# A change to a kernel

A Trainium2 kernel in Tile for eight cores. Each change is traced through the code before it is run; then its result is given, and at the end why.

## The inputs

From the reference program:

~~~python
kernel_name = 'mk_hybrid_d1_jaxref_r8_749510'
~~~

The reference program's inputs, by name, type and shape, before any split over the cores:

~~~text
L0_attn_a_h: bfloat16 [8, 512, 128]
L0_attn_a_Wl: bfloat16 [128, 128]
L0_attn_a_Wr: bfloat16 [128, 128]
L0_attn_a_att_l: bfloat16 [1, 16]
L0_attn_a_att_r: bfloat16 [1, 16]
L0_attn_a_Wf: bfloat16 [128, 128]
L0_attn_a_ln_gamma: bfloat16 [128]
L0_attn_a_ln_beta: bfloat16 [128]
L0_attn_b_Wq: bfloat16 [128, 128]
L0_attn_b_Wk: bfloat16 [128, 128]
L0_attn_b_Wv: bfloat16 [128, 128]
L0_attn_b_Wo: bfloat16 [128, 128]
L0_attn_b_bo: bfloat16 [128]
L0_ffn_router_w: bfloat16 [8, 128]
L0_ffn_w1: bfloat16 [8, 128, 512]
L0_ffn_w2: bfloat16 [8, 512, 128]
~~~

## The kernel

This version passes the check below.

~~~python
import numpy as np
import concourse.bass as bass
from concourse import mybir
F32 = mybir.dt.float32
BF16 = mybir.dt.bfloat16
U32 = mybir.dt.uint32
I32 = mybir.dt.int32
ACT = mybir.ActivationFunctionType
ALU = mybir.AluOpType
AX = mybir.AxisListType
P = 128
EPS = 1e-5
SHIFT, LO, TINY, BIG = 50.0, 1e-30, 1e-37, 1e30
BOUND = ((SHIFT + 81.0) / (128.0 * 8.0 ** -0.5)) ** 8
def input_shard_spec():
    return {"L0_attn_a_h": (("core_a", "core_b", "hbm"), None, None)}
def _consts():
    import ml_dtypes
    bf = ml_dtypes.bfloat16
    p = np.arange(P)
    ident = np.eye(P)
    upper = (p[:, None] < p[None, :]).astype(np.float32)
    incl = upper + ident
    ones = np.ones((P, P))
    block = (p[:, None] // 16 == p[None, :] // 16).astype(np.float32)
    rep16 = (p[:, None] == p[None, :] % 16).astype(np.float32)
    diag = (p[:, None] <= p[None, :]).astype(np.float32)
    off = (p[:, None] > p[None, :]).astype(np.float32)
    sel = (((p[:, None] // 8) % 4) == np.arange(4)[None, :]).astype(np.float32)
    thr = np.broadcast_to(1024.0 * np.arange(9)[None, :], (P, 9))
    iota = np.broadcast_to(np.arange(8.0)[None, :], (P, 8))
    a1 = np.concatenate([ident, block, ones, rep16], 1).astype(bf)
    head = (p[:, None] // 8 == p[None, :] // 8).astype(np.float32)
    a2 = np.concatenate([head, upper, incl, diag, off, -30000.0 * (1 - diag), -30000.0 * (1 - off)], 1).astype(bf)
    f = np.concatenate([sel, thr, iota, np.full((P, 1), EPS), np.ones((P, 1)), ident], 1).astype(np.float32)
    dim = 8
    inv = 1.0 / 10000.0 ** (np.arange(0, dim, 2, dtype=np.float32) / dim)
    fr = np.arange(512, dtype=np.float32)[:, None] * inv[None, :].astype(np.float32)
    emb = np.concatenate([fr, fr], -1)
    cos, sin = np.cos(emb).T, np.sin(emb).T
    sgn = np.where(np.arange(8) < 4, -1.0, 1.0)[:, None]
    cosT = np.tile(cos, (16, 1))
    sinT = np.tile(sin * sgn, (16, 1))
    sc = 8.0 ** -0.5
    cs = np.concatenate([cosT * sc, sinT * sc, cosT, sinT], 1).astype(bf)
    r, e = np.arange(64) // 8, np.arange(64) % 8
    base = np.stack([(e[:, None] < np.arange(8)) | ((e[:, None] == np.arange(8)) & (r[:, None] < k)) for k in range(8)])
    return a1, a2, f, cs, base.astype(np.float32)
def kernel(tc, ins, outs):
    nc = tc.nc
    out = outs[0]
    x_d = ins["L0_attn_a_h"]
    consts = _consts()
    a1_d, a2_d, f_d, cs_d, base_d = (nc.inline_tensor(v, name=f"c_{i}") for i, v in enumerate(consts))
    with (
        tc.sbuf_pool(name="cst", bufs=1) as cst,
        tc.sbuf_pool(name="wk", bufs=2) as wk,
        tc.sbuf_pool(name="hp", bufs=10) as hp,
        tc.psum_pool(name="pb", bufs=2) as pb,
        tc.psum_pool(name="py", bufs=2) as py,
        tc.psum_pool(name="ps", bufs=2) as ps,
    ):
        uid = [0]
        def nm(s):
            uid[0] += 1
            return f"{s}_{uid[0]}"
        def C(shape, dt, name):
            return cst.tile(shape, dt, name=nm(name))
        def B(shape, dt, name):
            return pb.tile(shape, dt, name=nm(name), tag="b")
        def Y(shape, dt, name):
            return py.tile(shape, dt, name=nm(name), tag="y")
        def S(shape, dt, name):
            return ps.tile(shape, dt, name=nm(name), tag="s")
        def load(eng, shape, src, name, dt=BF16):
            t = C(shape, dt, name)
            eng.dma_start(out=t[:], in_=src)
            return t
        nc.scalar.preload_act_table_set("natural_log_exp_and_others")
        x_sb = C([P, 4, P], BF16, "x_sb")
        nc.sync.dma_start(out=x_sb[:].rearrange("p (a b) d -> p a b d", b=2), in_=x_d[0].rearrange("(a p b) d -> p a b d", a=2, b=2))
        wr_raw = load(nc.scalar, [P, P], ins["L0_attn_a_Wr"][:, :], "wr_raw")
        ca = load(nc.sync, [P, 4 * P], a1_d[:, :], "ca")
        ident, block, ones, rep16 = (ca[:, i * P:(i + 1) * P] for i in range(4))
        att16 = load(nc.scalar, [16, 1], ins["L0_attn_a_att_r"][:, :].rearrange("o d -> d o"), "att16")
        wf_raw = load(nc.sync, [P, P], ins["L0_attn_a_Wf"][:, :], "wf_raw")
        cf = load(nc.sync, [P, consts[2].shape[1]], f_d[:, :], "cf", F32)
        sel4, thr, iota, one1 = cf[:, 0:4], cf[:, 4:13], cf[:, 13:21], cf[:, 22:23]
        identf = cf[:, 23:23 + P]
        epsc = C([P, 1], F32, "epsc")
        nc.vector.memset(epsc[:], EPS)
        rw_raw = load(nc.sync, [8, P], ins["L0_ffn_router_w"][:, :], "rw_raw")
        gam = load(nc.sync, [P, P], ins["L0_attn_a_ln_gamma"][:].unsqueeze(0).to_broadcast([P, P]), "gam")
        bet = load(nc.sync, [P, P], ins["L0_attn_a_ln_beta"][:].unsqueeze(0).to_broadcast([P, P]), "bet")
        wq_raw, wk_raw, wv_raw, wo_raw = (load(nc.sync, [P, P], ins["L0_attn_b_" + k][:, :], k) for k in ("Wq", "Wk", "Wv", "Wo"))
        ca2 = load(nc.sync, [P, 7 * P], a2_d[:, :], "ca2")
        w1 = C([P, 8, 512], BF16, "w1")
        w2 = C([P, 8, 4, P], BF16, "w2")
        for n, c in enumerate((0, 4)):
            nc.sync.dma_start(out=w1[:, c:c + 4], in_=ins["L0_ffn_w1"][c:c + 4].rearrange("e d f -> d e f"))
            nc.sync.dma_start(out=w2[:, c:c + 4], in_=ins["L0_ffn_w2"][c:c + 4].rearrange("e (p j) d -> p e j d", j=4))
        head, upper, incl = (ca2[:, i * P:(i + 1) * P] for i in range(3))
        masks, bars = ca2[:, 3 * P:5 * P], ca2[:, 5 * P:7 * P]
        cs = load(nc.sync, [P, 4, 512], cs_d[:, :].rearrange("p (a t) -> p a t", a=4), "cs")
        bo = load(nc.gpsimd, [P, P], ins["L0_attn_b_bo"][:].unsqueeze(0).to_broadcast([P, P]), "bo")
        pid = nc.gpsimd.partition_id()
        before = load(nc.gpsimd, [64, 8], base_d[bass.ds(pid, 1), :, :].rearrange("o p e -> (o p) e"), "before", F32)
        def H(t, a):
            return t[:, 2 * a:2 * a + 2]
        def stats(src, a0, n, mv, by_act=False):
            st = wk.tile([P, 4, 6], F32, name=nm("st"), tag="st")
            for t in range(n):
                nc.vector.bn_stats(st[:, t, :], src[:, a0 + t, :])
            for t in range(n):
                nc.vector.bn_aggr(mv[:, a0 + t, :], st[:, t, :])
            v = mv[:, a0:a0 + n, 1]
            if by_act:
                ln = wk.tile([P, n], F32, name=nm("ln"), tag="ln")
                nc.scalar.activation(ln[:], v, ACT.Ln, bias=epsc[:])
                return nc.scalar.activation(v, ln[:], ACT.Exp, scale=-0.5)
            w = wk.tile([P, n], F32, name=nm("nw_w"), tag="nw_w")
            a = wk.tile([P, n], F32, name=nm("nw_a"), tag="nw_a")
            r = wk.tile([P, n], F32, name=nm("nw_r"), tag="nw_r")
            nc.vector.tensor_scalar(w[:], v, EPS, -0.5, op0=ALU.add, op1=ALU.mult)
            nc.vector.tensor_scalar(r[:].bitcast(I32), w[:].bitcast(I32), -0.5, float(0x5F3759DF - 2**22 - 2**30), op0=ALU.mult, op1=ALU.add)
            for it in range(2):
                for t in range(n):
                    c = slice(t, t + 1)
                    nc.vector.scalar_tensor_tensor(a[:, c], r[:, c], r[:, c], w[:, c], op0=ALU.mult, op1=ALU.mult)
                for t in range(n):
                    c = slice(t, t + 1)
                    nc.vector.scalar_tensor_tensor(v[:, c] if it else r[:, c], a[:, c], 1.5, r[:, c], op0=ALU.add, op1=ALU.mult)
        def normalize(dst, src, mv, a0, n):
            for t in range(a0, a0 + n):
                last = nc.vector.tensor_scalar(dst[:, t, :], src[:, t, :], mv[:, t, 0:1], mv[:, t, 1:2], op0=ALU.subtract, op1=ALU.mult)
            return last
        def transposed(src, name):
            pt = S([P, P], BF16, "pt")
            nc.tensor.transpose(pt[:], src[:], ident)
            w = C([P, P], BF16, name)
            nc.scalar.copy(w[:], pt[:])
            return w
        mv0 = C([P, 4, 2], F32, "mv0")
        stats(x_sb, 0, 4, mv0, by_act=True)
        hn = C([P, 4, P], BF16, "hn")
        normalize(hn, x_sb, mv0, 0, 4)
        WrT = transposed(wr_raw, "WrT")
        attp = S([P, 1], F32, "attp")
        nc.tensor.matmul(attp[:], rep16[0:16, :], att16[:], start=True, stop=True)
        attf = C([P, 1], F32, "attf")
        nc.scalar.copy(attf[:], attp[:])
        Afull = C([P, P], BF16, "Afull")
        nc.scalar.activation(Afull[:], block, ACT.Copy, scale=attf[:, 0:1])
        gp = S([P, P], F32, "gp")
        nc.tensor.matmul(gp[:], wr_raw[:], Afull[:], start=True, stop=True)
        G01 = C([P, P], BF16, "G01")
        nc.scalar.activation(G01[:], gp[:], ACT.Copy, scale=0.01)
        WfT = transposed(wf_raw, "WfT")
        pt = Y([P, 512], BF16, "ptT")
        for t in range(4):
            nc.tensor.transpose(pt[:, t * P:(t + 1) * P], hn[:, t, :], ident)
        hnT = C([P, 512], BF16, "hnT")
        nc.vector.tensor_copy(hnT[:], pt[:])
        frT = Y([P, 512], F32, "frT")
        nc.tensor.matmul(frT[:], WrT[:], hnT[:], start=True, stop=True)
        lk = C([P, 512], BF16, "lk")
        nc.scalar.activation(lk[:], frT[:], ACT.Relu, scale=0.99)
        srT = S([P, 512], F32, "srT")
        nc.tensor.matmul(srT[:], G01[:], hnT[:], start=True, stop=False)
        scored = nc.tensor.matmul(srT[:], Afull[:], lk[:], start=False, stop=True)
        nmax = C([P, 1], F32, "nmax")
        nc.vector.tensor_reduce(nmax[:], srT[:], axis=AX.X, op=ALU.max, negate=True)
        pa = C([P, 512], F32, "pa")
        la = C([P, 1], F32, "la")
        nc.scalar.activation(pa[:], srT[:], ACT.Exp, bias=nmax[:], accum_out=la[:])
        scr = C([P, 512], F32, "scr")
        ctx = C([P, 1], F32, "ctx")
        nc.vector.scalar_tensor_tensor(scr[:], pa[:], 1.0, frT[:], op0=ALU.mult, op1=ALU.mult, accum_out=ctx[:])
        rl = C([P, 1], F32, "rl")
        nc.vector.reciprocal(rl[:], la[:])
        c32 = C([P, 1], F32, "c32")
        chi, clo = C([P, 1], BF16, "chi"), C([P, 1], BF16, "clo")
        nc.vector.tensor_scalar(c32[:], ctx[:], rl[:, 0:1], None, op0=ALU.mult)
        nc.vector.tensor_scalar(chi[:], ctx[:], rl[:, 0:1], None, op0=ALU.mult)
        nc.vector.tensor_tensor(clo[:], c32[:], chi[:], op=ALU.subtract)
        okp = C([P, 1], F32, "okp")
        def rotated(w):
            r = C([P, P], BF16, "rot")
            wv, rv = (t[:].rearrange("p (h u i) -> p h u i", u=2, i=4) for t in (w, r))
            nc.gpsimd.tensor_copy(rv[:, :, 0, :], wv[:, :, 1, :])
            nc.gpsimd.tensor_copy(rv[:, :, 1, :], wv[:, :, 0, :])
            return r
        ws = {}
        g, G = C([P, 2, P], F32, "g"), C([P, 2, P], BF16, "G")
        f = C([P, 2], F32, "f")
        def b_weights():
            for k, raw in (("q", wq_raw), ("ku", wk_raw), ("v", wv_raw), ("o", wo_raw)):
                ws[k] = transposed(raw, "w" + k)
            ws["qr"] = rotated(ws["q"])
            gp = S([P, 2, P], F32, "gp")
            for n, k in enumerate(("q", "ku")):
                nc.tensor.matmul(gp[:, n, :], ws[k][:], ws[k][:], start=True, stop=True)
            nc.scalar.copy(g[:], gp[:])
            nc.gpsimd.tensor_scalar(G[:], g[:], 1e4, -1e4, op0=ALU.min, op1=ALU.max)
            nc.gpsimd.tensor_tensor(G[:], G[:], head.unsqueeze(1).to_broadcast([P, 2, P]), op=ALU.mult)
        def b_norms():
            g2p = S([P, 2, P], F32, "g2p")
            for n in range(2):
                nc.tensor.matmul(g2p[:, n, :], G[:, n, :], G[:, n, :], start=True, stop=True)
            for n in range(2):
                nc.scalar.activation(g[:, n, :], g2p[:, n, :], ACT.Square, accum_out=f[:, n:n + 1])
        def b_bound():
            fb = C([P, 2], BF16, "fb")
            nc.gpsimd.tensor_copy(fb[:], f[:])
            fh_ = S([P, 2], F32, "fhead")
            nc.tensor.matmul(fh_[:], head, fb[:], start=True, stop=True)
            nc.scalar.copy(f[:], fh_[:])
            nc.gpsimd.tensor_scalar(okp[:], f[:, 0:1], f[:, 1:2], BOUND, op0=ALU.mult, op1=ALU.is_le)
        def b_key_weights():
            wk_ok = C([P, P], BF16, "wk_ok")
            nc.gpsimd.tensor_scalar(wk_ok[:], wk_raw[:], okp[:, 0:1], None, op0=ALU.mult)
            ws["k"] = transposed(wk_ok, "wk")
            ws["kr"] = rotated(ws["k"])
        with tc.issue_after(scored.ins):
            b_weights()
        fh = Y([P, P], F32, "fh")
        nc.tensor.matmul(fh[:], chi[:].to_broadcast([P, P]), WfT[:], start=True, stop=False)
        nc.tensor.matmul(fh[:], clo[:].to_broadcast([P, P]), WfT[:], start=False, stop=True)
        xb = C([P, 4, P], F32, "xb")
        nc.gpsimd.tensor_tensor(xb[:], x_sb[:], bet[:].unsqueeze(1).to_broadcast([P, 4, P]), op=ALU.add)
        y = C([P, 4, P], F32, "y")
        z = C([P, 4, P], F32, "z")
        x1 = C([P, 4, P], F32, "x1")
        mv1 = C([P, 4, 2], F32, "mv1")
        def attn_a_y(a):
            for t in (2 * a, 2 * a + 1):
                nc.vector.scalar_tensor_tensor(y[:, t, :], x_sb[:, t, :], mv0[:, t, 1:2], fh[:], op0=ALU.mult, op1=ALU.add)
        def attn_a_tail(a, by_act):
            stats(y, 2 * a, 2, mv1, by_act)
            for t in (2 * a, 2 * a + 1):
                nc.vector.scalar_tensor_tensor(z[:, t, :], y[:, t, :], mv1[:, t, 0:1], gam[:], op0=ALU.subtract, op1=ALU.mult)
            for t in (2 * a, 2 * a + 1):
                nc.vector.scalar_tensor_tensor(x1[:, t, :], z[:, t, :], mv1[:, t, 1:2], xb[:, t, :], op0=ALU.mult, op1=ALU.add)
        rsum = C([8, 1], F32, "rsum")
        rwc = C([8, P], F32, "rwc")
        rwT = C([P, 8], F32, "rwT")
        def router_weights():
            nc.vector.tensor_reduce(rsum[:], rw_raw[:], axis=AX.X, op=ALU.add)
            nc.vector.tensor_scalar(rsum[:], rsum[:], 1.0 / P, None, op0=ALU.mult)
            nc.vector.tensor_scalar(rwc[:], rw_raw[:], rsum[:, 0:1], None, op0=ALU.subtract)
            ptr = S([P, 8], F32, "ptr")
            nc.tensor.transpose(ptr[:], rwc[:], identf[0:8, 0:8])
            nc.vector.tensor_copy(rwT[:], ptr[:])
        def warm(n, after):
            w = B([P, 4, 256], F32, "warm")
            with tc.issue_after(after.ins):
                for i in range(n):
                    nc.tensor.matmul(w[:, i % 4, :], ident, ca[:, 0:256], start=True, stop=True)
        class Moe:
            def __init__(self, x_in, dst):
                self.x_in, self.dst = x_in, dst
                self.mv = C([P, 4, 2], F32, "mv")
                self.xn = C([P, 4, P], BF16, "xn")
                self.xTf = C([P, 4, P], F32, "xTf")
                self.xnT = C([P, 4, P], BF16, "xnT")
                self.top = C([P, 4, 8], F32, "top")
                self.idx = C([P, 4, 8], U32, "idx")
                self.mk = C([P, 4, 2, 8], BF16, "mk")
                self.M = C([P, 4, 8], BF16, "M")
                self.ybf = C([P, 2, 8, 2, P], BF16, "ybf")
                self.D = C([P, 4, 8, P], BF16, "D")
                self.cw = C([P, 4, 8], F32, "cw")
                self.cwb = C([P, 4, 8], BF16, "cwb")
                self.sum = C([P, 4, P], F32, "sum")
            def prep(self, a, by_act=False, fill=False):
                pf = S([P, 2, P], F32, "pf")
                for b in range(2):
                    t_ = nc.tensor.transpose(pf[:, b, :], self.x_in[:, 2 * a + b, :], identf)
                self.rstd = stats(self.x_in, 2 * a, 2, self.mv, by_act)
                if fill:
                    warm(8, t_)
                normalize(self.xn, self.x_in, self.mv, 2 * a, 2)
                pt = S([P, 2, P], BF16, "ptx")
                for b in range(2):
                    t_ = nc.tensor.transpose(pt[:, b, :], self.xn[:, 2 * a + b, :], ident)
                if fill:
                    warm(2, t_)
                nc.vector.tensor_copy(H(self.xnT, a), pt[:])
                nc.vector.tensor_copy(H(self.xTf, a), pf[:])
            def route(self, a):
                lg = S([P, 2, 8], F32, "lg")
                for b in range(2):
                    nc.tensor.matmul(lg[:, b, :], self.xTf[:, 2 * a + b, :], rwT[:], start=True, stop=True)
                for b in range(2):
                    nc.vector.max(self.top[:, 2 * a + b, :], lg[:, b, :])
                for b in range(2):
                    nc.vector.max_index(self.idx[:, 2 * a + b, :], self.top[:, 2 * a + b, :], lg[:, b, :])
                mk = H(self.mk, a)
                nc.vector.tensor_tensor(mk, H(self.idx, a)[:, :, 0:2].unsqueeze(3).to_broadcast([P, 2, 2, 8]),
                                        iota.unsqueeze(1).unsqueeze(1).to_broadcast([P, 2, 2, 8]), op=ALU.is_equal)
                nc.vector.tensor_tensor(H(self.M, a), mk[:, :, 0, :], mk[:, :, 1, :], op=ALU.add)
            def counts(self, ok=None):
                n = P + (2 if ok is not None else 0)
                M = self.M
                cp = S([8, n], F32, "cp")
                for t in range(4):
                    nc.tensor.matmul(cp[:, 0:P], M[:, t, :], ones, start=t == 0, stop=t == 3, skip_group_check=True)
                if ok is not None:
                    nc.tensor.matmul(cp[:, P:n], ones[:, 0:8], ok, start=True, stop=True, skip_group_check=True)
                cnt = C([8, n], F32, "cnt")
                nc.vector.tensor_copy(cnt[:], cp[:])
                allc = C([64, n], F32, "allc")
                with tc.collective(replica_groups=[list(range(8))], shared_outs=[allc[:]], sems=1) as cc:
                    (recv,) = cc.sems
                    inc = cc.remote_dma_broadcast_einops(allc[:], cnt[:], remote_sem=recv, repeat="R p f -> S (R p) f")
                    cc.wait_inc(recv, inc, acquire=[allc[:]])
                rk = S([P, 2, 2, 8], F32, "rk")
                Mv = M[:].rearrange("p (a b) e -> p a b e", b=2)
                def mm(o, l, r, **kw):
                    nc.tensor.matmul(o, l, r, skip_group_check=True, **kw)
                mm(rk[:], upper, Mv[:, :, 1:2, :].to_broadcast([P, 2, 2, 8]), start=True, stop=False)
                mm(rk[:, :, 0, :], upper, Mv[:, :, 0, :], start=False, stop=False)
                mm(rk[:, :, 1, :], incl, Mv[:, :, 0, :], start=False, stop=False)
                for b in range(2):
                    mm(rk[:, 1, :, :], ones, Mv[:, 0, b:b + 1, :].to_broadcast([P, 2, 8]), start=False, stop=False)
                top, wt = self.top, C([P, 4, 2], F32, "wt")
                nc.vector.tensor_tensor(wt[:, :, 0], top[:, :, 0], top[:, :, 1], op=ALU.subtract)
                nc.vector.tensor_tensor(wt[:, :, 0], wt[:, :, 0], self.mv[:, :, 1], op=ALU.mult)
                nc.scalar.activation(wt[:, :, 0], wt[:, :, 0], ACT.Tanh, scale=0.5)
                nc.vector.tensor_scalar(wt[:, :, 1], wt[:, :, 0], -0.5, 0.5, op0=ALU.mult, op1=ALU.add)
                nc.vector.tensor_scalar(wt[:, :, 0], wt[:, :, 0], 0.5, 0.5, op0=ALU.mult, op1=ALU.add)
                mm(rk[:], allc[:, 0:P], before[:].unsqueeze(1).unsqueeze(1).to_broadcast([64, 2, 2, 8]), start=False, stop=True)
                rk4 = rk[:].rearrange("p a b e -> p (a b) e")
                mkr = C([P, 4, 2, 8], F32, "mkr")
                nc.vector.tensor_tensor(mkr[:], self.mk[:], rk4.unsqueeze(2).to_broadcast([P, 4, 2, 8]), op=ALU.mult)
                pos = C([P, 8], F32, "pos")
                nc.vector.tensor_reduce(pos[:], mkr[:].rearrange("p t k e -> p (t k) e"), axis=AX.X, op=ALU.add)
                ge = C([P, 8, 9], F32, "ge")
                nc.vector.tensor_tensor(ge[:], pos[:].unsqueeze(2).to_broadcast([P, 8, 9]), thr.unsqueeze(1).to_broadcast([P, 8, 9]), op=ALU.is_ge)
                oh = C([P, 8, 8], F32, "oh")
                nc.vector.tensor_tensor(oh[:], ge[:, :, 0:8], ge[:, :, 1:9], op=ALU.subtract)
                nc.vector.tensor_tensor(oh[:], oh[:], wt[:].rearrange("p t k -> p (t k)").unsqueeze(2).to_broadcast([P, 8, 8]), op=ALU.mult)
                ohv = oh[:].rearrange("p (t k) c -> p t k c", k=2)
                nc.vector.tensor_tensor(self.cw[:], ohv[:, :, 0, :], ohv[:, :, 1, :], op=ALU.add)
                nc.vector.tensor_copy(self.cwb[:], self.cw[:])
                return allc
            def up(self, a, c):
                hps = B([P, 4, 256], F32, "hps")
                for j in range(4):
                    nc.tensor.matmul(hps[:, j, :], w1[:, c, j::4], H(self.xnT, a).rearrange("p b q -> p (b q)"), start=True, stop=True)
                ht = hp.tile([P, 4, 2, P], BF16, name=nm("ht"), tag="ht")
                self.last = nc.scalar.activation(ht[:].rearrange("p j b q -> p (j b q)"), hps[:].rearrange("p j q -> p (j q)"), ACT.Gelu)
                return ht
            def down(self, a, c, ht, keep, pool):
                if c >= keep:
                    yp = Y([P, 2, P], F32, "yd")
                else:
                    if c % 2 == 0:
                        self.yp = Y([P, 2, 2, P], F32, "yp")
                    yp = self.yp[:, c % 2]
                for b in range(2):
                    for j in range(4):
                        nc.tensor.matmul(yp[:, b, :], ht[:, j, b, :], w2[:, c, j, :], start=j == 0, stop=j == 3)
                d, s = H(self.dst, a), H(self.sum, a)
                if c >= keep:
                    for b in range(2):
                        nc.vector.scalar_tensor_tensor(d[:, b, :] if c == 7 else s[:, b, :], yp[:, b, :], self.cw[:, 2 * a + b, c:c + 1],
                                                       s[:, b, :], op0=ALU.mult, op1=ALU.add)
                elif c % 2:
                    nc.scalar.copy(self.ybf[:, a, c - 1:c + 1], self.yp[:])
                if c == keep - 1:
                    self.gather(a, keep, d if keep == 8 else s, pool)
            def gather(self, a, n, d, pool):
                D = H(self.D, a)
                for b, lo, hi, eng in pool:
                    eng.tensor_tensor(D[:, b, lo:hi], ident.unsqueeze(1).to_broadcast([P, hi - lo, P]),
                                      self.cwb[:, 2 * a + b, lo:hi].unsqueeze(2).to_broadcast([P, hi - lo, P]), op=ALU.mult)
                acc = S([P, 2, P], F32, "acc")
                for b in range(2):
                    for c in range(n):
                        nc.tensor.matmul(acc[:, b, :], D[:, b, c, :], self.ybf[:, a, c, b, :], start=c == 0, stop=c == n - 1)
                nc.vector.tensor_tensor(d, acc[:], H(self.x_in, a), op=ALU.add)
            def work(self, a, keep, pool):
                return [(lambda c=c: self.up(a, c), lambda ht, c=c: self.down(a, c, ht, keep, pool)) for c in range(8)]
        x2 = C([P, 4, P], F32, "x2")
        xq = C([P, 4, P], BF16, "xq")
        xqT = C([P, 512], BF16, "xqT")
        qk = C([P, 2, 512], BF16, "qk")
        k4 = C([P, 4, 512], BF16, "k4")
        va = C([P, 4, 16, 9], BF16, "va")
        nc.gpsimd.memset(va[:], 1.0)
        shift = C([P, 1], F32, "shift")
        nc.gpsimd.memset(shift[:], -SHIFT)
        tiny = C([1, P], BF16, "tiny")
        nc.gpsimd.memset(tiny[:], TINY)
        sums = C([1, 32, 9], BF16, "sums")
        nc.gpsimd.memset(sums[:], 0.0)
        nc.gpsimd.memset(sums[:, :, 8], 1.0)
        x2b = C([P, 4, P], F32, "x2b")
        mv2 = C([P, 4, 2], F32, "mv2")
        okb = C([P, 2], F32, "okb")
        okh = C([P, 2], BF16, "okh")
        ready = [None]
        def b_qk(a, wk_, wkr_):
            sl = slice(256 * a, 256 * a + 256)
            pa_ = S([P, 2, 256], F32, "qk_a")
            nc.tensor.matmul(pa_[:, 0, :], ws["q"][:], xqT[:, sl], start=True, stop=True)
            nc.tensor.matmul(pa_[:, 1, :], wk_[:], xqT[:, sl], start=True, stop=True)
            t1 = wk.tile([P, 2, 256], BF16, name=nm("t1"), tag="t1")
            nc.vector.tensor_tensor(t1[:], pa_[:], cs[:, 0:4:2, sl], op=ALU.mult)
            pr_ = S([P, 2, 256], F32, "qk_r")
            nc.tensor.matmul(pr_[:, 0, :], ws["qr"][:], xqT[:, sl], start=True, stop=True)
            nc.tensor.matmul(pr_[:, 1, :], wkr_[:], xqT[:, sl], start=True, stop=True)
            t2 = wk.tile([P, 2, 256], BF16, name=nm("t2"), tag="t2")
            nc.vector.tensor_tensor(t2[:], pr_[:], cs[:, 1:4:2, sl], op=ALU.mult)
            nc.vector.tensor_tensor(qk[:, :, sl], t1[:], t2[:], op=ALU.add)
            for i in range(4):
                ready[0] = nc.vector.tensor_scalar(k4[:, i, sl], qk[:, 1, sl], sel4[:, i:i + 1], None, op0=ALU.mult)
        def b_prep(a, by_act=False):
            stats(x2, 2 * a, 2, mv2, by_act)
            normalize(xq, x2, mv2, 2 * a, 2)
            nc.gpsimd.tensor_tensor(H(x2b, a), H(x2, a), bo[:].unsqueeze(1).to_broadcast([P, 2, P]), op=ALU.add)
            pt = S([P, 2, P], BF16, "ptq")
            for b in range(2):
                nc.tensor.transpose(pt[:, b, :], xq[:, 2 * a + b, :], ident)
            sl = slice(256 * a, 256 * a + 256)
            nc.vector.tensor_copy(xqT[:, sl].rearrange("p (q b) -> p b q", b=2), pt[:])
            b_qk(a, ws["k"], ws["kr"])
            vp = S([P, 2, P], F32, "vp")
            for n in range(2):
                nc.tensor.matmul(vp[:, n, :], xqT[:, (2 * a + n) * P:(2 * a + n + 1) * P], ws["v"][:], start=True, stop=True)
            nc.vector.tensor_copy(va[:, 2 * a:2 * a + 2, :, 0:8], vp[:].rearrange("p n (h d) -> p n h d", d=8))
        def new_op():
            op = Y([P, 2, 16, 9], F32, "op")
            nc.tensor.matmul(op[:].rearrange("p n h d -> p (n h d)"), tiny[:], sums[:].rearrange("o h d -> o (h d)"), start=True, stop=False, skip_group_check=True)
            return op
        def b_attend(a, on_pe):
            op = new_op()
            blocks = [(0, 0, 256), (1, 128, 128)] if a == 0 else [(1, 256, 128), (2, 256, 256), (3, 384, 128)]
            units = []
            for j, q0, nq in blocks:
                per = 512 // nq
                banks = [(j, q0, nq, g, range(i, i + per)) for i in range(0, 4, per) for g in range(4)]
                units += [banks[n:n + 2] for n in range(0, len(banks), 2)]
            last = [None]
            def scores(u):
                sp = B([P, 2, 512], F32, "sp")
                j, q0, nq = u[0][:3]
                m0 = q0 - j * P
                barred = units.index(u) in on_pe
                if barred:
                    for b in range(2):
                        nc.tensor.matmul(sp[:, b, :], ident, bars[:, m0:m0 + nq].unsqueeze(1).to_broadcast([P, 512 // nq, nq]),
                                         start=True, stop=False, skip_group_check=True)
                for n in range(len(u[0][4])):
                    for b, (j, q0, nq, g, hs) in enumerate(u):
                        gs = slice(32 * g, 32 * g + 32)
                        nc.tensor.matmul(sp[:, b, n * nq:(n + 1) * nq], k4[gs, hs[n], j * P:(j + 1) * P], qk[gs, 0, q0:q0 + nq],
                                         start=not barred, stop=True, tile_position=(32 * g, 0), skip_group_check=barred)
                pr = hp.tile([P, 2, 512], BF16, name=nm("pr"), tag="ht")
                last[0] = nc.scalar.activation(pr[:].rearrange("p a q -> p (a q)"), sp[:].rearrange("p a q -> p (a q)"), ACT.Exp, bias=shift[:])
                if barred:
                    return pr
                prv = pr[:].rearrange("p a (n q) -> p (a n) q", q=nq)
                with tc.issue_after(ready[0].ins):
                    nc.vector.tensor_tensor(prv, prv, masks[:, m0:m0 + nq].unsqueeze(1).to_broadcast([P, 1024 // nq, nq]), op=ALU.mult)
                return pr
            def values(u, pr):
                for b, (j, q0, nq, g, hs) in enumerate(u):
                    for n, i in enumerate(hs):
                        for q in range(0, nq, P):
                            qb = (q0 + q) // P - 2 * a
                            h = 4 * g + i
                            nc.tensor.matmul(op[:, qb, h, :], pr[:, b, n * nq + q:n * nq + q + P], va[:, j, h, :],
                                             start=False, stop=True, skip_group_check=True)
            stream([(lambda u=u: scores(u), lambda pr, u=u: values(u, pr)) for u in units])
            return op, last[0]
        def b_attend_safe(a):
            op = new_op()
            neg = C([P, 2, P], F32, "neg")
            nc.vector.tensor_scalar(neg[:, 0, :], upper, BIG, -BIG, op0=ALU.mult, op1=ALU.add)
            nc.vector.tensor_scalar(neg[:, 1, :], upper, -BIG, None, op0=ALU.mult)
            for qb in (2 * a, 2 * a + 1):
                k0 = 1 if qb == 0 else 0
                blocks = range(k0, 2)
                for g in range(4):
                    gs = slice(32 * g, 32 * g + 32)
                    sp = B([P, 4, 2, P], F32, "sps")
                    for i in range(4):
                        nc.tensor.matmul(sp[:, i, k0:2, :], qk[gs, 0, qb * P:(qb + 1) * P], k4[gs, i, (qb - 1 + k0) * P:(qb + 1) * P],
                                         start=True, stop=True, tile_position=(32 * g, 0))
                    sm = wk.tile([P, 4, 2, P], F32, name=nm("sm"), tag="sm")
                    nc.vector.tensor_tensor(sm[:, :, k0:2, :], sp[:, :, k0:2, :], neg[:, k0:2, :].unsqueeze(1).to_broadcast([P, 4, 2 - k0, P]), op=ALU.add)
                    mx = wk.tile([P, 4], F32, name=nm("mx"), tag="mx")
                    nc.vector.tensor_reduce(mx[:], sm[:, :, k0:2, :], axis=AX.XY, op=ALU.max, negate=True)
                    pr = hp.tile([P, 4, 2, P], BF16, name=nm("prs"), tag="ht")
                    pt = S([P, 4, 2, P], BF16, "pts")
                    for i in range(4):
                        nc.scalar.activation(pr[:, i, k0:2, :], sm[:, i, k0:2, :], ACT.Exp, bias=mx[:, i:i + 1])
                        for kb in blocks:
                            nc.tensor.transpose(pt[:, i, kb, :], pr[:, i, kb, :], ident)
                    pk = hp.tile([P, 4, 2, P], BF16, name=nm("pks"), tag="ht")
                    nc.vector.tensor_copy(pk[:, :, k0:2, :], pt[:, :, k0:2, :])
                    for i in range(4):
                        for kb in blocks:
                            h = 4 * g + i
                            nc.tensor.matmul(op[:, qb - 2 * a, h, :], pk[:, i, kb, :], va[:, qb - 1 + kb, h, :],
                                             start=False, stop=True, skip_group_check=True)
            return op
        def b_out(a, op, x3, watch):
            rl2 = wk.tile([P, 2, 16], F32, name=nm("rl2"), tag="rl2")
            nc.vector.reciprocal(rl2[:], op[:, :, :, 8])
            ob = wk.tile([P, 2, P], BF16, name=nm("ob"), tag="ob")
            nc.vector.tensor_tensor(ob[:].rearrange("p n (h d) -> p n h d", d=8), op[:, :, :, 0:8], rl2[:].unsqueeze(3).to_broadcast([P, 2, 16, 8]), op=ALU.mult)
            if watch:
                t = wk.tile([P, 2, 16], F32, name=nm("okt"), tag="okt")
                nc.vector.scalar_tensor_tensor(t[:], op[:, :, :, 8], LO, ones[:, 0:32].rearrange("p (n h) -> p n h", n=2), op0=ALU.is_ge, op1=ALU.mult,
                                               accum_out=okb[:, a:a + 1])
                nc.vector.tensor_tensor(okh[:, a:a + 1], okb[:, a:a + 1], okp[:], op=ALU.mult)
            pt = S([P, 2, P], BF16, "pto")
            for n in range(2):
                nc.tensor.transpose(pt[:, n, :], ob[:, n, :], ident)
            obT = wk.tile([P, 256], BF16, name=nm("obT"), tag="obT")
            nc.vector.tensor_copy(obT[:], pt[:].rearrange("p n q -> p (n q)"))
            pp = S([P, 2, P], F32, "pp")
            for b in range(2):
                nc.tensor.matmul(pp[:, b, :], obT[:, b::2], ws["o"][:], start=True, stop=True)
            nc.vector.tensor_tensor(H(x3, a), pp[:], H(x2b, a), op=ALU.add)
        def stream(work, lag=2):
            held = []
            for first, second in work:
                held.append((second, first()))
                if len(held) > lag:
                    f, r = held.pop(0)
                    f(r)
            for f, r in held:
                f(r)
        def store(x4, a):
            every = C([P, 8, 256], BF16, "every")
            with tc.collective(replica_groups=[list(range(8))], shared_outs=[every[:]], sems=1) as cc:
                (recv,) = cc.sems
                inc = cc.remote_dma_broadcast_einops(every[:], H(x4, a).rearrange("p t d -> p (t d)"), remote_sem=recv, repeat="R p f -> S p R f")
                cc.wait_inc(recv, inc, acquire=[every[:]])
            ov = out[:, :, :].rearrange("r (a p b) d -> a p r (b d)", a=2, b=2)[a]
            nc.sync.dma_start(out=ov[:, 0:4], in_=every[:, 0:4, :])
            nc.scalar.dma_start(out=ov[:, 4:8], in_=every[:, 4:8, :])
        m1 = Moe(x1, x2)
        router_weights()
        attn_a_y(0)
        attn_a_tail(0, True)
        m1.prep(0, True, True)
        with tc.issue_after(m1.rstd.ins):
            nc.scalar.preload_act_table_set("gelu_and_others")
            b_norms()
            attn_a_y(1)
            attn_a_tail(1, False)
            m1.prep(1)
            m1.route(0)
            m1.route(1)
            m1.counts()
            b_bound()
            b_key_weights()
            first = ((0, 0, 8, nc.vector), (1, 0, 6, nc.gpsimd), (1, 6, 8, nc.vector))
            stream(m1.work(0, 8, first))
            b_prep(0)
            stream(m1.work(1, 6, ((0, 0, 6, nc.gpsimd), (1, 0, 6, nc.gpsimd))), 1)
        with tc.issue_after(m1.last.ins):
            nc.scalar.preload_act_table_set("natural_log_exp_and_others")
            b_prep(1)
        x3 = C([P, 4, P], F32, "x3")
        x4 = C([P, 4, P], BF16, "x4")
        m2 = Moe(x3, x4)
        with tc.issue_after(m1.last.ins):
            op0, _ = b_attend(0, (0, 1, 2, 3, 4, 5))
            b_out(0, op0, x3, True)
            m2.prep(0, True)
            m2.rstd0 = m2.rstd
            m2.route(0)
            op1, last = b_attend(1, ())
        b_out(1, op1, x3, True)
        m2.prep(1)
        m2.route(1)
        with tc.issue_after(last.ins), tc.issue_after(m2.rstd0.ins):
            nc.scalar.preload_act_table_set("gelu_and_others")
            allc = m2.counts(okh[:])
            fp = S([1, 2], F32, "fp")
            nc.tensor.matmul(fp[:], one1[0:64, :], allc[:, P:P + 2], start=True, stop=True)
            fs = C([1, 1], F32, "fs")
            fl = C([1, 1], I32, "fl")
            nc.vector.tensor_reduce(fs[:], fp[:], axis=AX.X, op=ALU.add)
            nc.vector.tensor_scalar(fl[:], fs[:], 2.0 * 64 * 32 * P - 0.5, None, op0=ALU.is_lt)
            flag = nc.values_load(fl[0:1, 0:1], min_val=0, max_val=1)
            stream(m2.work(0, 8, first))
            store(x4, 0)
            stream(m2.work(1, 6, ((0, 0, 6, nc.vector), (1, 0, 6, nc.gpsimd))), 1)
            store(x4, 1)
        with tc.If(flag > 0):
            x3s = C([P, 4, P], F32, "x3s")
            x4s = C([P, 4, P], BF16, "x4s")
            m3 = Moe(x3s, x4s)
            kur = rotated(ws["ku"])
            for a in range(2):
                b_qk(a, ws["ku"], kur)
                b_out(a, b_attend_safe(a), x3s, False)
                m3.prep(a)
                m3.route(a)
            m3.counts()
            for a in range(2):
                stream(m3.work(a, 8, first))
                store(x4s, a)
~~~

## The check

Each version is built for the chip and then run in the instruction-level simulator with its race detector on. The run must end, and the outputs must be finite and agree with the reference within bounds. A version can fail by a data race, a semaphore race, a deadlock, NaN or inf, wrong values, a read of memory that it has not written, or a refusal by the build. The simulator fills memory that was never written with NaN and refuses most reads of bytes that still belong to an earlier tile. Tile gives a tile its slot at its first write; tiles of one tag take their slots in the order in which the code first writes them, while other ready work may be reordered; a deadlock over slots is found when the kernel is built.

## Change 1, to the kernel above

~~~diff
--- before.py
+++ after.py
@@ -183,23 +183,28 @@
         nc.vector.tensor_scalar(c32[:], ctx[:], rl[:, 0:1], None, op0=ALU.mult)
         nc.vector.tensor_scalar(chi[:], ctx[:], rl[:, 0:1], None, op0=ALU.mult)
         nc.vector.tensor_tensor(clo[:], c32[:], chi[:], op=ALU.subtract)
-        okp = C([P, 1], F32, "okp")
+        okp, selok = C([P, 1], F32, "okp"), C([P, 4], F32, "selok")
         def rotated(w):
             r = C([P, P], BF16, "rot")
-            wv, rv = (t[:].rearrange("p (h u i) -> p h u i", u=2, i=4) for t in (w, r))
+            wv, rv = (t.rearrange("p (h u i) -> p h u i", u=2, i=4) for t in (w, r[:]))
             nc.gpsimd.tensor_copy(rv[:, :, 0, :], wv[:, :, 1, :])
             nc.gpsimd.tensor_copy(rv[:, :, 1, :], wv[:, :, 0, :])
-            return r
+            return r[:]
         ws = {}
         g, G = C([P, 2, P], F32, "g"), C([P, 2, P], BF16, "G")
         f = C([P, 2], F32, "f")
         def b_weights():
-            for k, raw in (("q", wq_raw), ("ku", wk_raw), ("v", wv_raw), ("o", wo_raw)):
-                ws[k] = transposed(raw, "w" + k)
-            ws["qr"] = rotated(ws["q"])
+            pt = S([P, 4, P], BF16, "ptw")
+            wT = C([P, 4, P], BF16, "wT")
+            for n, (k, raw) in enumerate((("q", wq_raw), ("k", wk_raw), ("v", wv_raw), ("o", wo_raw))):
+                nc.tensor.transpose(pt[:, n, :], raw[:], ident)
+                ws[k] = wT[:, n, :]
+            nc.scalar.copy(wT[:], pt[:])
+            for k in "qk":
+                ws[k + "r"] = rotated(ws[k])
             gp = S([P, 2, P], F32, "gp")
-            for n, k in enumerate(("q", "ku")):
-                nc.tensor.matmul(gp[:, n, :], ws[k][:], ws[k][:], start=True, stop=True)
+            for n, k in enumerate(("q", "k")):
+                nc.tensor.matmul(gp[:, n, :], ws[k], ws[k], start=True, stop=True)
             nc.scalar.copy(g[:], gp[:])
             nc.gpsimd.tensor_scalar(G[:], g[:], 1e4, -1e4, op0=ALU.min, op1=ALU.max)
             nc.gpsimd.tensor_tensor(G[:], G[:], head.unsqueeze(1).to_broadcast([P, 2, P]), op=ALU.mult)
@@ -216,11 +221,7 @@
             nc.tensor.matmul(fh_[:], head, fb[:], start=True, stop=True)
             nc.scalar.copy(f[:], fh_[:])
             nc.gpsimd.tensor_scalar(okp[:], f[:, 0:1], f[:, 1:2], BOUND, op0=ALU.mult, op1=ALU.is_le)
-        def b_key_weights():
-            wk_ok = C([P, P], BF16, "wk_ok")
-            nc.gpsimd.tensor_scalar(wk_ok[:], wk_raw[:], okp[:, 0:1], None, op0=ALU.mult)
-            ws["k"] = transposed(wk_ok, "wk")
-            ws["kr"] = rotated(ws["k"])
+            nc.gpsimd.tensor_scalar(selok[:], sel4, okp[:, 0:1], None, op0=ALU.mult)
         with tc.issue_after(scored.ins):
             b_weights()
         fh = Y([P, P], F32, "fh")
@@ -272,13 +273,15 @@
                 self.cw = C([P, 4, 8], F32, "cw")
                 self.cwb = C([P, 4, 8], BF16, "cwb")
                 self.sum = C([P, 4, P], F32, "sum")
-            def prep(self, a, by_act=False, fill=False):
+            def lead(self, a, by_act=False, fill=False):
                 pf = S([P, 2, P], F32, "pf")
                 for b in range(2):
                     t_ = nc.tensor.transpose(pf[:, b, :], self.x_in[:, 2 * a + b, :], identf)
-                self.rstd = stats(self.x_in, 2 * a, 2, self.mv, by_act)
+                (nc.scalar.copy if by_act else nc.vector.tensor_copy)(H(self.xTf, a), pf[:])
                 if fill:
                     warm(8, t_)
+            def prep(self, a, by_act=False, fill=False):
+                self.rstd = stats(self.x_in, 2 * a, 2, self.mv, by_act)
                 normalize(self.xn, self.x_in, self.mv, 2 * a, 2)
                 pt = S([P, 2, P], BF16, "ptx")
                 for b in range(2):
@@ -286,7 +289,6 @@
                 if fill:
                     warm(2, t_)
                 nc.vector.tensor_copy(H(self.xnT, a), pt[:])
-                nc.vector.tensor_copy(H(self.xTf, a), pf[:])
             def route(self, a):
                 lg = S([P, 2, 8], F32, "lg")
                 for b in range(2):
@@ -401,21 +403,21 @@
         okb = C([P, 2], F32, "okb")
         okh = C([P, 2], BF16, "okh")
         ready = [None]
-        def b_qk(a, wk_, wkr_):
+        def b_qk(a, sel):
             sl = slice(256 * a, 256 * a + 256)
             pa_ = S([P, 2, 256], F32, "qk_a")
-            nc.tensor.matmul(pa_[:, 0, :], ws["q"][:], xqT[:, sl], start=True, stop=True)
-            nc.tensor.matmul(pa_[:, 1, :], wk_[:], xqT[:, sl], start=True, stop=True)
+            nc.tensor.matmul(pa_[:, 0, :], ws["q"], xqT[:, sl], start=True, stop=True)
+            nc.tensor.matmul(pa_[:, 1, :], ws["k"], xqT[:, sl], start=True, stop=True)
             t1 = wk.tile([P, 2, 256], BF16, name=nm("t1"), tag="t1")
             nc.vector.tensor_tensor(t1[:], pa_[:], cs[:, 0:4:2, sl], op=ALU.mult)
             pr_ = S([P, 2, 256], F32, "qk_r")
-            nc.tensor.matmul(pr_[:, 0, :], ws["qr"][:], xqT[:, sl], start=True, stop=True)
-            nc.tensor.matmul(pr_[:, 1, :], wkr_[:], xqT[:, sl], start=True, stop=True)
+            nc.tensor.matmul(pr_[:, 0, :], ws["qr"], xqT[:, sl], start=True, stop=True)
+            nc.tensor.matmul(pr_[:, 1, :], ws["kr"], xqT[:, sl], start=True, stop=True)
             t2 = wk.tile([P, 2, 256], BF16, name=nm("t2"), tag="t2")
             nc.vector.tensor_tensor(t2[:], pr_[:], cs[:, 1:4:2, sl], op=ALU.mult)
             nc.vector.tensor_tensor(qk[:, :, sl], t1[:], t2[:], op=ALU.add)
             for i in range(4):
-                ready[0] = nc.vector.tensor_scalar(k4[:, i, sl], qk[:, 1, sl], sel4[:, i:i + 1], None, op0=ALU.mult)
+                ready[0] = nc.vector.tensor_scalar(k4[:, i, sl], qk[:, 1, sl], sel[:, i:i + 1], None, op0=ALU.mult)
         def b_prep(a, by_act=False):
             stats(x2, 2 * a, 2, mv2, by_act)
             normalize(xq, x2, mv2, 2 * a, 2)
@@ -425,10 +427,10 @@
                 nc.tensor.transpose(pt[:, b, :], xq[:, 2 * a + b, :], ident)
             sl = slice(256 * a, 256 * a + 256)
             nc.vector.tensor_copy(xqT[:, sl].rearrange("p (q b) -> p b q", b=2), pt[:])
-            b_qk(a, ws["k"], ws["kr"])
+            b_qk(a, selok)
             vp = S([P, 2, P], F32, "vp")
             for n in range(2):
-                nc.tensor.matmul(vp[:, n, :], xqT[:, (2 * a + n) * P:(2 * a + n + 1) * P], ws["v"][:], start=True, stop=True)
+                nc.tensor.matmul(vp[:, n, :], xqT[:, (2 * a + n) * P:(2 * a + n + 1) * P], ws["v"], start=True, stop=True)
             nc.vector.tensor_copy(va[:, 2 * a:2 * a + 2, :, 0:8], vp[:].rearrange("p n (h d) -> p n h d", d=8))
         def new_op():
             op = Y([P, 2, 16, 9], F32, "op")
@@ -524,7 +526,7 @@
             nc.vector.tensor_copy(obT[:], pt[:].rearrange("p n q -> p (n q)"))
             pp = S([P, 2, P], F32, "pp")
             for b in range(2):
-                nc.tensor.matmul(pp[:, b, :], obT[:, b::2], ws["o"][:], start=True, stop=True)
+                nc.tensor.matmul(pp[:, b, :], obT[:, b::2], ws["o"], start=True, stop=True)
             nc.vector.tensor_tensor(H(x3, a), pp[:], H(x2b, a), op=ALU.add)
         def stream(work, lag=2):
             held = []
@@ -548,22 +550,24 @@
         router_weights()
         attn_a_y(0)
         attn_a_tail(0, True)
+        m1.lead(0, True, True)
         m1.prep(0, True, True)
         with tc.issue_after(m1.rstd.ins):
             nc.scalar.preload_act_table_set("gelu_and_others")
             b_norms()
             attn_a_y(1)
             attn_a_tail(1, False)
-            m1.prep(1)
+            m1.lead(1)
             m1.route(0)
             m1.route(1)
             m1.counts()
+            m1.prep(1)
             b_bound()
-            b_key_weights()
             first = ((0, 0, 8, nc.vector), (1, 0, 6, nc.gpsimd), (1, 6, 8, nc.vector))
-            stream(m1.work(0, 8, first))
-            b_prep(0)
-            stream(m1.work(1, 6, ((0, 0, 6, nc.gpsimd), (1, 0, 6, nc.gpsimd))), 1)
+            work = m1.work(0, 6, ((0, 0, 6, nc.vector), (1, 0, 6, nc.gpsimd)))
+            last = m1.work(1, 4, ((0, 0, 4, nc.gpsimd), (1, 0, 4, nc.gpsimd)))
+            work += last[:2] + [(lambda: b_prep(0), lambda r: None)] + last[2:]
+            stream(work)
         with tc.issue_after(m1.last.ins):
             nc.scalar.preload_act_table_set("natural_log_exp_and_others")
             b_prep(1)
@@ -573,16 +577,18 @@
         with tc.issue_after(m1.last.ins):
             op0, _ = b_attend(0, (0, 1, 2, 3, 4, 5))
             b_out(0, op0, x3, True)
+            m2.lead(0)
             m2.prep(0, True)
             m2.rstd0 = m2.rstd
             m2.route(0)
             op1, last = b_attend(1, ())
         b_out(1, op1, x3, True)
-        m2.prep(1)
+        m2.lead(1)
         m2.route(1)
         with tc.issue_after(last.ins), tc.issue_after(m2.rstd0.ins):
             nc.scalar.preload_act_table_set("gelu_and_others")
             allc = m2.counts(okh[:])
+            m2.prep(1)
             fp = S([1, 2], F32, "fp")
             nc.tensor.matmul(fp[:], one1[0:64, :], allc[:, P:P + 2], start=True, stop=True)
             fs = C([1, 1], F32, "fs")
@@ -598,10 +604,10 @@
             x3s = C([P, 4, P], F32, "x3s")
             x4s = C([P, 4, P], BF16, "x4s")
             m3 = Moe(x3s, x4s)
-            kur = rotated(ws["ku"])
             for a in range(2):
-                b_qk(a, ws["ku"], kur)
+                b_qk(a, sel4)
                 b_out(a, b_attend_safe(a), x3s, False)
+                m3.lead(a)
                 m3.prep(a)
                 m3.route(a)
             m3.counts()
~~~

### Trace

1. Hunks in order.
- `okp` gains a companion `selok` [128, 4]. `rotated` takes and returns access patterns.
- `b_weights` transposes four weights into one PSUM tile `ptw` (tag "s"), copies it once to `wT`, and builds `qr` and `kr` there.
- `b_key_weights` goes. `b_bound` ends by writing `selok` on GpSimd.
- `Moe.prep` splits. `lead` holds the fp32 transposes, the `xTf` copy and the first `warm`. `prep` holds `stats`, `normalize`, the bf16 transposes and the `xnT` copy.
- `b_qk` takes `sel`. `ws` entries lose their `[:]`.
- `m1`: `lead(0)`, `prep(0)`, `lead(1)`, `route(0)`, `route(1)`, `counts()`, then `prep(1)`. The two halves' streams are joined with `b_prep(0)` inside, and the keeps become 6 and 4.
- `m2`: `lead(1)`, `route(1)`, `counts`, then `prep(1)`. `m3`: `lead`, `prep` and `route` for each half, then `counts`.

2. `ptw` is [128, 4, 128] bf16, which is 4·128·2 = 1024 bytes, inside one 2 KiB bank. Four transposes write disjoint 256-byte column ranges. Nothing accumulates there, and the PSUM page of the Trainium skill allows several transposes packed in one bank on that ground. `nc.scalar.copy(wT[:], pt[:])` reads all four after they are written. `ws[k] = wT[:, n, :]` is only an access pattern taken early; its first read, in `rotated`, stands after the copy. This closes.

3. Do the operands of `rotated` and `selok` suit GpSimd? `wT`, `r`, `sel4`, `okp` and `selok` are all in SBUF, so no PSUM operand reaches that engine. `selok` is written at the end of `b_bound`, and `b_prep(0)` comes later in the code. Scaling the selector by a 0 or 1 per partition zeroes whole k rows when a head fails the bound. `okp` is constant within a head through the `head` matmul, and `rotated` stays inside a head, so the zero lands on the same rows as zeroed weights would give. The fallback passes `sel4`, unscaled. This closes.

4. Does `xTf` have its data before `route`? `lead` writes `H(self.xTf, a)` from `pf`, by ScalarE for `m1` half 0 and by VectorE otherwise. Both engines may read PSUM. `route(a)` reads `self.xTf[:, 2 * a + b, :]`, and for each half `lead(a)` precedes it in all three users. `route` writes `top`, `idx`, `mk` and `M` and takes nothing from `mv` or `xn`. This closes on the `lead` calls.

5. What does `counts` read that `prep` writes? Its reads are `M`, `mk`, `top`, `before`, `thr`, and this one:
`nc.vector.tensor_tensor(wt[:, :, 0], wt[:, :, 0], self.mv[:, :, 1], op=ALU.mult)`.
The slice takes t = 0, 1, 2, 3. Who writes `self.mv`? Only `stats`, through `nc.vector.bn_aggr(mv[:, a0 + t, :], ...)` and the in-place rstd write to `v = mv[:, a0:a0 + n, 1]`. `stats` is called on `self.mv` only in `prep`, with a0 = 2a and n = 2.

For `m1`, `prep(0, True, True)` writes t = 0 and 1. Then come `lead(1)`, `route(0)` and `route(1)`, none of which calls `stats` on `self.mv`. `attn_a_tail(1, False)` calls it on `mv1`, another tile. Then `m1.counts()` reads t = 0..3. `m1.prep(1)`, which would write t = 2 and 3, is the next statement.

6. Could the scheduler put the later write first? Dependencies are drawn from access history in code order. At the read, `mv[:, 2:4, 1]` has no earlier writer, so no read-after-write edge exists. The later `bn_aggr` into those bytes is a write after a read and must wait for it. So the read sees bytes nobody wrote, on every schedule.

Could the bytes hold something harmless? `self.mv = C([P, 4, 2], F32, "mv")` comes from the pool with `bufs=1` under a fresh name from `nm`, so its slot is its own. Half of it is filled by `prep(0)` and the other half is untouched. The simulator's NaN fill is what stands there.

7. Consequence if the run went on: `wt[:, 2:4, 0]` becomes NaN, passes through `Tanh` into both weights, then `oh`, `cw` and `cwb`, and so the expert sums of the second half. NaN would follow, but it stems from the unwritten read and comes after it.

8. The same question for `m2`: `prep(0, True)` writes t = 0, 1; `m2.counts(okh[:])` stands before `m2.prep(1)`. The same two rows are unwritten. For `m3`, both `prep` calls precede `m3.counts()`, so that path is sound.

9. The joined stream, with lag 2: units 0–7 are half 0, 8 and 9 are half 1 with c = 0 and 1, and unit 10 is `b_prep(0)`. At trip 0, `first` runs alone. At trip 5, `first` is up c = 5 and `second` is down c = 3. At trip 9, down c = 7 of half 0 runs and writes `x2` tiles 0 and 1. Trip 10 then calls `b_prep(0)`, which reads them, already written. Its `second` ignores its argument. The final trips drain units 16, 17 and 18.

10. `keep` of 6: c = 0..5 go in pairs through `self.yp` into `ybf`, and the gather fires at c = 5 into `s`. c = 6 updates `s`, and c = 7 writes `d`. `D[:, b, 0:6]` is filled for both b. With keep 4 the gather fires at c = 3 and c = 4..7 follow. `sum` is written by the gather before c = keep reads it. Each pool tuple covers its range. This closes.

11. Weighing: one fault is certain on every schedule, the read of `m1.mv[:, 2:4, 1]` in `counts` before `prep(1)`, and `m2` repeats it. The other changed places closed. The forecast is failure by a read of memory that was never written; NaN reported as such is the nearest alternative label, since the fill turns that read into NaN at once.

Verdict before the run: it reads memory that it has not written, or goes out of bounds (chance of passing: 3 in 100).

### Result

The version read memory that it had not written, or went out of bounds.

~~~text
concourse.bass_interp.WorkerFailure: Worker process crashed during simulation: 1 (exit code 1), 2 (exit code 1), 3 (exit code 1), 4 (exit code 1), 5 (exit code 1), 6 (exit code 1), 7 (exit code 1), 8 (exit code 1)
Worker 1 raised RuntimeError: Attempt to read data for sbuf tensor mv_80_277 (id: 75) accessed memory that's partially uninitialized
(The other workers' errors are in this exception's `raised`, and on stderr.)
~~~

## Trying a fix

Step 5 already found this fault, and step 8 its twin in `m2`. The tensor `mv_80_277` that the message calls partially uninitialized is a `Moe` `self.mv`. `stats` has to fill both halves before `counts`; calling it in `lead` supplies that and leaves `prep(1)` after `counts`.

~~~diff
--- before.py
+++ after.py
@@ -279,8 +279,8 @@
                     t_ = nc.tensor.transpose(pf[:, b, :], self.x_in[:, 2 * a + b, :], identf)
                 (nc.scalar.copy if by_act else nc.vector.tensor_copy)(H(self.xTf, a), pf[:])
+                self.rstd = stats(self.x_in, 2 * a, 2, self.mv, by_act)
                 if fill:
                     warm(8, t_)
             def prep(self, a, by_act=False, fill=False):
-                self.rstd = stats(self.x_in, 2 * a, 2, self.mv, by_act)
                 normalize(self.xn, self.x_in, self.mv, 2 * a, 2)
                 pt = S([P, 2, P], BF16, "ptx")
@@ -578,5 +578,5 @@
             op0, _ = b_attend(0, (0, 1, 2, 3, 4, 5))
             b_out(0, op0, x3, True)
-            m2.lead(0)
+            m2.lead(0, True)
             m2.prep(0, True)
             m2.rstd0 = m2.rstd
~~~

Every `lead(a)` precedes its `counts`, so all four rows of `mv` are written for `m1`, `m2` and `m3`. `m2.lead(0, True)` keeps `rstd` an instruction for `m2.rstd0.ins`; it also moves that `xTf` copy to ScalarE, which may read PSUM. No tile is added. The first run stopped early, so a fault in the joined stream or the fallback could still show, but steps 9 and 10 find the stream in order. Chance of passing: 87 in 100.

The patched version passed the check.

The pass confirms that `mv` is filled before `counts` in `m1` and `m2`; the patched version was not run on a chip. The patch cures the fault. It gives up one part of the split: half 1's `stats` no longer stands after `counts`, though `normalize` and the bf16 transposes still do. Another place to mend is `counts`: its multiply by `self.mv[:, :, 1]` could be moved after `prep(1)`, but only together with all that depends on it, from the `Tanh` to `cw` and `cwb`.

## Why change 1 failed

The rule comes from the check: most reads of memory that nobody has written are refused, and this VectorE multiply's is one of them. A read placed before its writer in the code gets no dependency on it. In the kernel before the change, `m1.prep(1)` and `m2.prep(1)` stood before `counts` and protected the read.

A chip would be harmed too (not run): the multiply would take whatever SBUF held, so the second half's tokens get wrong expert weights.

The trace in hindsight. The forecast was right. Step 5 decided it, by listing the writers of `self.mv` against the four rows that `counts` reads; step 6 showed that no reordering helps. These recounts hold: 1024 bytes for `ptw`, t = 0 and 1 written, units 0–7, 8, 9 and 10. Step 9 is false in its last sentence: the joined list has 8 + 2 + 1 + 6 = 17 units, numbered 0 to 16, and with lag 2 the final loop drains only units 15 and 16; there are no units 17 and 18. The slip does not touch the verdict. Step 5's list of reads also leaves out the constants `ones`, `upper` and `incl` and the argument `ok`, none of which `prep` writes. The result settles step 11's doubt between an unwritten read and a NaN report: the simulator refused the read itself. Step 8's second fault, in `m2`, did not show by itself in a run; the patched version lacks it, since `m2.lead(1)` now calls `stats` before `m2.counts(okh[:])`.

To carry over. When a method is split so that part of it runs later, list every buffer the later part writes, and check each read that now stands between the two parts, row by row where one call fills only half a tile.
